# A change to a kernel

A Trainium2 kernel in raw Bass. Each change is traced through the code before it is run; then its result is given, and at the end why.

## The inputs

From the reference program:

~~~python
kernel_name = 'mk_cond_seq_d2_seqx_r8_4ff1f2'
~~~

The reference program's inputs, by name, type and shape:

~~~text
x: float32 [4, 256, 128]
itok_B_6_14: int32 [4]
condB_theta: float32 [4]
condB_phi: float32 [4]
L0_cond_ln_g: float32 [128]
L0_cond_ln_b: float32 [128]
L0_cond_subj_emb: float32 [32, 64]
L0_cond_hyp_w1: float32 [64, 128]
L0_cond_hyp_b1: float32 [128]
L0_cond_hyp_w2: float32 [128, 128]
L0_cond_hyp_b2: float32 [128]
L0_cond_sty_w1: float32 [128, 64]
L0_cond_sty_b1: float32 [64]
L0_cond_sty_w2: float32 [64, 256]
L0_cond_sty_b2: float32 [256]
L0_cond_router_w: float32 [128, 8]
L0_cond_exp_w1: float32 [8, 128, 512]
L0_cond_exp_b1: float32 [8, 512]
L0_cond_exp_w2: float32 [8, 512, 128]
L0_cond_exp_b2: float32 [8, 128]
~~~

## The kernel

This version passes the check below. Parts that the changes do not touch are left out, as marked.

~~~python
from contextlib import ExitStack
import concourse.bass as bass
from concourse import mybir
ALU = mybir.AluOpType
ACT = mybir.ActivationFunctionType
F32 = mybir.dt.float32
F32R = mybir.dt.float32r
I32 = mybir.dt.int32
U32 = mybir.dt.uint32
P = 128
B = 4
T = 256
D = 128
E = 8
FF = 512
C = FF // P
NT = B * T // P
HALF = 512
TH = HALF // P
N = B * T
SUBJECTS, SE, SH = 32, 64, 128
UNITS = 2 * C
PASS = 2 * UNITS
AHEAD = 3
GATE_AT = 1
WCOLS = FF + C * D
IDENT, PARTNER = 0, 128
(LN_G, LN_B, HYP_B1, HYP_B2, STY_B1, STY_BG, STY_BB) = range(256, 263)
ANGLE = 263
ROUTER = ANGLE + B
EXPERT_NO = ROUTER + E
EXP_B2 = EXPERT_NO + E
NPAR = EXP_B2 + E
HYP_W2, STY_W1, HYP_W1, STY_W2, SUBJ = 0, 128, 192, 320, 576
NSUB = 640
LN_EPS, TIME_EPS, GAMMA_EPS = 1e-5, 1e-8, 1e-8
TWO_PI_HI = 6.28125
TWO_PI_LO = 0.0019353071795864769
ROUND = 12582912.0
PI_BELOW = 3.1415925
HALF_PI = 1.5707963267948966
def moe_rotate(nc, x, itok, params, subnet, experts, biases, out):
    with ExitStack() as ctx:
        def sb(name, shape, dt=F32):
            return ctx.enter_context(nc.sbuf_tensor(name, shape, dt))
        def sem(name):
            return ctx.enter_context(nc.semaphore(name))
        par = sb("par", [P, NPAR])
        sub = sb("sub", [P, NSUB])
# ... lines 50 to 54 left out
        eps_ln, eps_time, one, half_pi = (consts[:, i:i + 1] for i in range(4))
        x_tok = sb("x_tok", [P, NT, D])
        z_tok = sb("z_tok", [P, NT, D])
        out_tok = sb("out_tok", [P, NT, D])
        tok_part = sb("tok_part", [P, NT, 6])
        tok_stat = sb("tok_stat", [P, NT, 2])
        tok_ln = sb("tok_ln", [P, NT])
        tok_guess = sb("tok_guess", [P, NT])
        tok_tmp = sb("tok_tmp", [P, 2, NT])
        tok_rstd = sb("tok_rstd", [P, NT])
        h = sb("h", [P, N])
        feat_part = sb("feat_part", [P, B, 6])
        feat_stat = sb("feat_stat", [P, B, 2])
        feat_ln = sb("feat_ln", [P, B])
        feat_guess = sb("feat_guess", [P, B])
# ... lines 70 to 73 left out
        x_hi = sb("x_hi", [P, N], F32R)
# ... lines 75 to 88 left out
        router_hi = sb("router_hi", [P, E], F32R)
        router_lo = sb("router_lo", [P, E], F32R)
# ... lines 91 to 97 left out
        gap_sum = sb("gap_sum", [P, NT])
        gates = sb("gates", [P, NT, 2])
        picked = sb("picked", [P, 2, NT, E])
        combine = sb("combine", [P, NT, E])
        combine_rows = sb("combine_rows", [E, N])
        w_raw = [sb(f"w_raw{i}", [P, WCOLS]) for i in range(2)]
        w_hi = [sb(f"w_hi{i}", [P, WCOLS], F32R) for i in range(2)]
        w_lo = [sb(f"w_lo{i}", [P, WCOLS], F32R) for i in range(2)]
        bias = [sb(f"bias{i}", [P, C]) for i in range(2)]
# ... lines 107 to 118 left out
        ps_hid = [ctx.enter_context(nc.psum_tensor(f"ps_hid{i}", [P, HALF], F32)) for i in range(4)]
        ps_out = [ctx.enter_context(nc.psum_tensor(f"ps_out{i}", [P, HALF], F32)) for i in range(2)]
        ps_aux = [ctx.enter_context(nc.psum_tensor(f"ps_aux{i}", [P, HALF], F32)) for i in range(2)]
        ps_final = [ps_aux, ps_hid[:2]]
        gate_dram = nc.dram_tensor("gate_dram", [E, N], F32, kind="Internal").ap()
        x_in = [sem(f"x_in{b}") for b in range(B)]
        par_in, sub_in, itok_in = sem("par_in"), sem("sub_in"), sem("itok_in")
        w_in = [sem(f"w_in{i}") for i in range(2)]
        bias_in = [sem(f"bias_in{i}") for i in range(2)]
        gate_in = [sem(f"gate_in{i}") for i in range(2)]
        gate_out = sem("gate_out")
        out_done = sem("out_done")
        pool_step = sem("pool_step")
        onehot_done, consts_done, angle_done, rotation_done = (
            sem("onehot_done"), sem("consts_done"), sem("angle_done"), sem("rotation_done"))
        w_lo0_done = sem("w_lo0_done")
        pe_raw, pe_z, pe_mlp = sem("pe_raw"), sem("pe_z"), sem("pe_mlp")
        pe_logit_rows, pe_logits, pe_gates, pe_final = (
            sem("pe_logit_rows"), sem("pe_logits"), sem("pe_gates"), sem("pe_final"))
        layer1_done, layer2_done = sem("layer1_done"), sem("layer2_done")
        raw_copied, mlp_copied = sem("raw_copied"), sem("mlp_copied")
        act_step = sem("act_step")
        tok_guessed, feat_guessed, h_done, x_hi_done = (
            sem("tok_guessed"), sem("feat_guessed"), sem("h_done"), sem("x_hi_done"))
        softplus_parts, gap_exp_done = sem("softplus_parts"), sem("gap_exp_done")
        logit_rows_copied, gates_copied = sem("logit_rows_copied"), sem("gates_copied")
        w_hi_done, w_lo_done = sem("w_hi_done"), sem("w_lo_done")
        last_gated, held_done = sem("last_gated"), sem("held_done")
        act_done, hi_done, lo_done = sem("act_done"), sem("hi_done"), sem("lo_done")
        trig_done, out_copied = sem("trig_done"), sem("out_copied")
        dve_step = sem("dve_step")
        styled = sem("styled")
        tok_stats, feat_stats, z_done, scaled_done, x_lo_done = (
            sem("tok_stats"), sem("feat_stats"), sem("z_done"), sem("scaled_done"), sem("x_lo_done"))
        router_done, logits_copied, gap_done, combine_done = (
            sem("router_done"), sem("logits_copied"), sem("gap_done"), sem("combine_done"))
        gated_done, acc_done = sem("gated_done"), sem("acc_done")
        x_view = x.rearrange("b (p j) d -> b p (j d)", p=P)
        out_view = out.rearrange("b (p j) d -> b p (j d)", p=P)
        ident = par[:, IDENT:IDENT + P]
        def w1(w, c):
            return w[:, c * P:(c + 1) * P]
        def w2(w, c):
            return w[:, FF + c * D:FF + (c + 1) * D]
        def half(a, n):
            return a[:, n * HALF:(n + 1) * HALF]
        block = ctx.enter_context(nc.Block())
        @block.sync
        def _(sp):
            for b in range(B):
                nc.sync.dma_start(x_tok[:, 2 * b:2 * b + 2, :].rearrange("p j d -> p (j d)"), x_view[b]).then_inc(x_in[b], 16)
            nc.sync.dma_start(w_raw[0][:], experts[0]).then_inc(w_in[0], 16)
            nc.sync.dma_start(bias[0][:], biases[0]).then_inc(bias_in[0], 16)
            nc.sync.dma_start(bias[1][:], biases[1]).then_inc(bias_in[1], 16)
            nc.sync.dma_start(w_raw[1][:], experts[1]).then_inc(w_in[1], 16)
            sp.wait_ge(gates_copied, 2)
            nc.sync.dma_start(gate_dram, combine_rows[:]).then_inc(gate_out, 16)
            sp.wait_ge(gate_out, 16)
            for e in (0, 1):
                nc.sync.dma_start(gate_all[e][:], gate_dram[e:e + 1, :].partition_broadcast(P)).then_inc(gate_in[e], 16)
            def prefetch(i, s, weights=True, more=True):
                e = 2 * i + s
                if more:
                    sp.wait_ge(act_done, UNITS * e)
                    nc.sync.dma_start(bias[1 - s][:], biases[bass.ds(e + 1, 1)].rearrange("e p c -> (e p) c")).then_inc(bias_in[1 - s], 16)
                    sp.wait_ge(gated_done, 2 * e)
                    nc.sync.dma_start(gate_all[1 - s][:], gate_dram[bass.ds(e + 1, 1), :].partition_broadcast(P)).then_inc(gate_in[1 - s], 16)
                if weights:
                    sp.wait_ge(w_lo_done, e + 1)
                    nc.sync.dma_start(w_raw[s][:], experts[bass.ds(e + 2, 1)].rearrange("e p c -> (e p) c")).then_inc(w_in[s], 16)
            prefetch(0, 0, more=False)
            prefetch(0, 1)
            with sp.Fori(1, 3) as i:
                prefetch(i, 0)
                prefetch(i, 1)
            prefetch(3, 0, weights=False)
            for b in (0, 1):
                sp.wait_ge(out_copied, b + 1)
                nc.sync.dma_start(out_view[b], out_tok[:, 2 * b:2 * b + 2, :].rearrange("p j d -> p (j d)")).then_inc(out_done, 16)
            sp.wait_ge(out_copied, 3)
            nc.sync.dma_start(out_view[2], out_tok[:, 4:6, :].rearrange("p j d -> p (j d)")).then_inc(out_done, 16)
            sp.wait_ge(out_done, 16 * B)
        @block.gpsimd
        def _(pool):
            steps = [0]
            def link(ins):
                steps[0] += 1
                ins.then_inc(pool_step, 1)
                pool.wait_ge(pool_step, steps[0])
            nc.gpsimd.dma_start(itok_i[:], itok.rearrange("(o b) -> o b", o=1).partition_broadcast(SUBJECTS)).then_inc(itok_in, 16)
            nc.gpsimd.memset(eps_ln, LN_EPS)
            nc.gpsimd.memset(eps_time, TIME_EPS)
            nc.gpsimd.memset(one, 1.0)
            nc.gpsimd.memset(half_pi, HALF_PI).then_inc(consts_done, 1)
            link(nc.gpsimd.iota(row_no[:], [[0, 1]], base=0, channel_multiplier=1, allow_small_or_imprecise_dtypes=True))
            pool.wait_ge(itok_in, 16)
            link(nc.gpsimd.tensor_copy(itok_f[:], itok_i[:]))
            nc.gpsimd.tensor_scalar(onehot[:], itok_f[:], row_no[:, 0:1], None, ALU.is_equal).then_inc(onehot_done, 1)
            pool.wait_ge(par_in, 16)
            a = par[:, ANGLE:ANGLE + B]
            link(nc.gpsimd.tensor_scalar(angle[:, 0, :], a, 0.15915494309189535, ROUND, ALU.mult, ALU.add))
            link(nc.gpsimd.tensor_scalar(angle[:, 0, :], angle[:, 0, :], ROUND, None, ALU.subtract))
            link(nc.gpsimd.tensor_scalar(angle[:, 1, :], angle[:, 0, :], TWO_PI_HI, None, ALU.mult))
            link(nc.gpsimd.tensor_scalar(angle[:, 2, :], angle[:, 0, :], TWO_PI_LO, None, ALU.mult))
            link(nc.gpsimd.tensor_tensor(angle[:, 3, :], a, angle[:, 1, :], ALU.subtract))
            link(nc.gpsimd.tensor_tensor(angle[:, 1, :], angle[:, 3, :], angle[:, 2, :], ALU.subtract))
            nc.gpsimd.tensor_scalar(angle[:, 0, :], angle[:, 1, :], PI_BELOW, -PI_BELOW, ALU.min, ALU.max).then_inc(angle_done, 1)
            pool.wait_ge(w_hi_done, 1)
            nc.gpsimd.tensor_tensor(w_lo[0][:], w_raw[0][:], w_hi[0][:].bitcast(F32), ALU.subtract).then_inc(w_lo_done, 1)
            pool.wait_ge(trig_done, 1)
            for b in range(B):
                nc.gpsimd.tensor_scalar(rot_tmp[:, 0, b, :], ident, cos_a[:, b:b + 1], None, ALU.mult)
                link(nc.gpsimd.tensor_scalar(rot_tmp[:, 1, b, :], par[:, PARTNER:PARTNER + D], sin_a[:, b:b + 1], None, ALU.mult))
            nc.gpsimd.tensor_tensor(rotation[:], rot_tmp[:, 0], rot_tmp[:, 1], ALU.add).then_inc(rotation_done, 1)
        @block.scalar
        def _(act):
            nc.scalar.dma_start(par[:], params).then_inc(par_in, 16)
            nc.scalar.dma_start(sub[:], subnet).then_inc(sub_in, 16)
            nc.scalar.preload_act_table_set("natural_log_exp_and_others")
            steps = [0]
            def link(ins):
                steps[0] += 1
                ins.then_inc(act_step, 1)
                act.wait_ge(act_step, steps[0])
            def copy_x_features(n):
                act.wait_ge(pe_raw, n + 1)
                nc.scalar.copy(acc[n][:], ps_aux[n][:]).then_inc(raw_copied, 1)
            def guess(n, stat, eps, ln, first, width, ready, done):
                act.wait_ge(ready, n + 1)
                s = slice(n * width, (n + 1) * width)
                link(nc.scalar.activation(ln[:, s], stat[:, s, 1], ACT.Ln, bias=eps))
                nc.scalar.activation(first[:, s], ln[:, s], ACT.Exp, scale=-0.5).then_inc(done, 1)
            def mlp(k, dst, rows, func, col):
                act.wait_ge(pe_mlp, k + 1)
                src = ps_hid[k // 5][0:rows, 8 * k:8 * k + B]
                if col is None:
                    ins = nc.scalar.copy(dst[:], src)
                else:
                    ins = nc.scalar.activation(dst[:], src, func, bias=par[0:rows, col:col + 1])
                ins.then_inc(mlp_copied, 1)
            def affine(n):
                act.wait_ge(pe_z, n + 1)
                nc.scalar.activation(half(h, n), ps_out[n][:], ACT.Identity, bias=par[:, LN_B:LN_B + 1],
                                     scale=par[:, LN_G:LN_G + 1]).then_inc(h_done, 1)
            def high_x(b):
                act.wait_ge(styled, b // 2 + 1)
                s = slice(b * T, (b + 1) * T)
                nc.scalar.activation(x_hi[:, s], h[:, s], ACT.Identity, bias=feat_shift[:, b:b + 1],
                                     scale=feat_scale[:, b:b + 1]).then_inc(x_hi_done, 1)
            act.wait_ge(consts_done, 1)
            act.wait_ge(par_in, 16)
            mlp(0, emb, SE, None, None)
            guess(0, tok_stat, eps_ln, tok_ln, tok_guess, TH, tok_stats, tok_guessed)
            mlp(1, hyp1, SH, ACT.Relu, HYP_B1)
            guess(1, tok_stat, eps_ln, tok_ln, tok_guess, TH, tok_stats, tok_guessed)
            mlp(2, hyp, SH, ACT.Identity, HYP_B2)
            mlp(3, sty1, SH // 2, ACT.Relu, STY_B1)
            affine(0)
            mlp(4, gamma_raw, P, ACT.Identity, STY_BG)
            mlp(5, beta, P, ACT.Identity, STY_BB)
            act.wait_ge(mlp_copied, 6)
            link(nc.scalar.activation(sp_abs[:], gamma_raw[:], ACT.Abs))
            link(nc.scalar.activation(sp_exp[:], sp_abs[:], ACT.Exp, scale=-1.0))
            nc.scalar.activation(sp_ln[:], sp_exp[:], ACT.Ln, bias=one).then_inc(softplus_parts, 1)
            guess(0, feat_stat, eps_time, feat_ln, feat_guess, 2, feat_stats, feat_guessed)
            act.wait_ge(w_in[0], 16)
            nc.scalar.copy(w_hi[0][:], w_raw[0][:]).then_inc(w_hi_done, 1)
            affine(1)
            high_x(0)
            high_x(1)
            copy_x_features(0)
            guess(1, feat_stat, eps_time, feat_ln, feat_guess, 2, feat_stats, feat_guessed)
            high_x(2)
            high_x(3)
            copy_x_features(1)
            def unit(i, k, first=False, split_next=True):
                s, q = k // UNITS, k % 4
                u = PASS * i + k
                if k % UNITS == 0:
                    act.wait_ge(bias_in[s], 16 * (i + 1))
                act.wait_ge(layer1_done, u + 1)
                b1 = bias[s][:, k % C:k % C + 1]
                if q != 3:
                    if not (first and k < 4):
                        act.wait_ge(layer2_done, u - 3)
                    nc.scalar.activation(hid_hi[q][:], ps_hid[q][:], ACT.Relu, bias=b1)
                if not (first and k < 4):
                    act.wait_ge(lo_done, u - 3)
                nc.scalar.activation(hid[q][:], ps_hid[q][:], ACT.Relu, bias=b1).then_inc(act_done, 1)
                if k % UNITS == 3 and split_next:
                    n = 1 - s
                    act.wait_ge(w_in[n], 16 * (i + 1 + s))
                    if not (first and s == 0):
                        act.wait_ge(layer2_done, PASS * i + s * UNITS)
                    nc.scalar.copy(w_hi[n][:], w_raw[n][:]).then_inc(w_hi_done, 1)
            for k in range(PASS):
                unit(0, k, first=True)
                if k < 2:
                    act.wait_ge(pe_logit_rows, k + 1)
                    nc.scalar.copy(half(logit_rows, k), ps_aux[k][0:E, :]).then_inc(logit_rows_copied, 1)
                if k in (5, 9):
                    n = k // 4 - 1
                    act.wait_ge(layer2_done, C * (n + 1))
                    nc.scalar.copy(held_out[n][:], ps_out[n][:]).then_inc(held_done, 1)
                if k == 3:
                    act.wait_ge(gap_done, 1)
                    nc.scalar.activation(gap_exp[:], gap[:], ACT.Exp).then_inc(gap_exp_done, 1)
                if k == 6:
                    for n in range(2):
                        act.wait_ge(pe_gates, n + 1)
                        nc.scalar.copy(half(combine_rows, n), ps_aux[n][0:E, :]).then_inc(gates_copied, 1)
                if k == 12:
                    act.wait_ge(angle_done, 1)
                    nc.scalar.activation(sin_a[:], angle[:, 0, :], ACT.Sin)
                    link(nc.scalar.activation(angle[:, 1, :], angle[:, 0, :], ACT.Abs))
# ... lines 334 to 346 left out
        def _(dve):
            steps = [0]
            def link(ins):
                steps[0] += 1
                ins.then_inc(dve_step, 1)
                dve.wait_ge(dve_step, steps[0])
            def token_stats(tiles):
                for t in tiles:
                    if t % 2 == 0:
                        dve.wait_ge(x_in[t // 2], 16)
                    ins = nc.vector.bn_stats(tok_part[:, t, :], x_tok[:, t, :])
                return ins
            def join_token_stats(n):
                for t in range(n * TH, (n + 1) * TH):
                    ins = nc.vector.bn_aggr(tok_stat[:, t, :], tok_part[:, t, :])
                ins.then_inc(tok_stats, 1)
            def refine(n, stat, eps, first, tmp, width, guessed):
                s = slice(n * width, (n + 1) * width)
                dve.wait_ge(guessed, n + 1)
                link(nc.vector.scalar_tensor_tensor(tmp[:, 0, s], stat[:, s, 1], eps, first[:, s], ALU.add, ALU.mult))
                return nc.vector.scalar_tensor_tensor(tmp[:, 1, s], tmp[:, 0, s], -0.5, first[:, s], ALU.mult, ALU.mult)
            def normalise(n):
                link(refine(n, tok_stat, eps_ln, tok_guess, tok_tmp, TH, tok_guessed))
                s = slice(n * TH, (n + 1) * TH)
                link(nc.vector.scalar_tensor_tensor(tok_rstd[:, s], tok_tmp[:, 1, s], 1.5, tok_guess[:, s], ALU.add, ALU.mult))
                for t in range(n * TH, (n + 1) * TH):
                    ins = nc.vector.tensor_scalar(z_tok[:, t, :], x_tok[:, t, :], tok_stat[:, t, 0:1], tok_rstd[:, t:t + 1],
                                                  ALU.subtract, ALU.mult)
                ins.then_inc(z_done, 1)
            def feature_stats(n):
                dve.wait_ge(h_done, n + 1)
                for b in (2 * n, 2 * n + 1):
                    ins = nc.vector.bn_stats(feat_part[:, b, :], h[:, b * T:(b + 1) * T])
                link(ins)
                for b in (2 * n, 2 * n + 1):
                    ins = nc.vector.bn_aggr(feat_stat[:, b, :], feat_part[:, b, :])
                ins.then_inc(feat_stats, 1)
            def style(n):
                s = slice(2 * n, 2 * n + 2)
                dve.wait_ge(feat_guessed, n + 1)
                nc.vector.scalar_tensor_tensor(feat_tmp[:, 2, s], gamma[:, s], GAMMA_EPS, feat_guess[:, s], ALU.add, ALU.mult).then_inc(dve_step, 1)
                steps[0] += 1
                refined = refine(n, feat_stat, eps_time, feat_guess, feat_tmp, 2, feat_guessed)
                steps[0] += 1
                refined.then_inc(dve_step, 1)
                link(nc.vector.tensor_tensor(feat_tmp[:, 3, s], feat_stat[:, s, 0], feat_tmp[:, 2, s], ALU.mult))
                nc.vector.scalar_tensor_tensor(feat_tmp[:, 4, s], feat_tmp[:, 1, s], 1.5, feat_tmp[:, 3, s], ALU.add, ALU.mult)
                link(nc.vector.scalar_tensor_tensor(feat_scale[:, s], feat_tmp[:, 1, s], 1.5, feat_tmp[:, 2, s], ALU.add, ALU.mult))
                nc.vector.tensor_tensor(feat_shift[:, s], beta[:, s], feat_tmp[:, 4, s], ALU.subtract).then_inc(styled, 1)
                dve.wait_ge(styled, n + 1)
                for b in (2 * n, 2 * n + 1):
                    c = slice(b * T, (b + 1) * T)
                    nc.vector.tensor_scalar(scaled[:, c], h[:, c], feat_scale[:, b:b + 1], feat_shift[:, b:b + 1],
                                            ALU.mult, ALU.add).then_inc(scaled_done, 1)
            def low_x(n):
                for b in (2 * n, 2 * n + 1):
                    c = slice(b * T, (b + 1) * T)
                    dve.wait_ge(x_hi_done, b + 1)
                    dve.wait_ge(scaled_done, b + 1)
                    ins = nc.vector.tensor_tensor(x_lo[:, c], scaled[:, c], x_hi[:, c].bitcast(F32), ALU.subtract)
                ins.then_inc(x_lo_done, 1)
            link(token_stats(range(0, 4)))
            join_token_stats(0)
            token_stats(range(4, 6))
            normalise(0)
            link(token_stats(range(6, 8)))
            join_token_stats(1)
            normalise(1)
            feature_stats(0)
            dve.wait_ge(softplus_parts, 1)
            link(nc.vector.tensor_scalar(sp_one[:], sp_exp[:], 1.0, None, ALU.add))
            link(nc.vector.scalar_tensor_tensor(sp_err[:], sp_one[:], -1.0, sp_exp[:], ALU.add, ALU.subtract))
            link(nc.vector.tensor_tensor(sp_log1p[:], sp_ln[:], sp_err[:], ALU.subtract))
            link(nc.vector.scalar_tensor_tensor(gamma[:], gamma_raw[:], 0.0, sp_log1p[:], ALU.max, ALU.add))
            style(0)
            low_x(0)
            feature_stats(1)
            dve.wait_ge(par_in, 16)
            link(nc.vector.tensor_copy(router_hi[:], par[:, ROUTER:ROUTER + E]))
            nc.vector.tensor_tensor(router_lo[:], par[:, ROUTER:ROUTER + E], router_hi[:].bitcast(F32), ALU.subtract).then_inc(router_done, 1)
            style(1)
            low_x(1)
            def pick_experts():
                dve.wait_ge(pe_logits, 1)
                link(nc.vector.tensor_copy(logits[:].rearrange("p t e -> p (t e)"), ps_aux[0][:, 0:NT * E]))
                for t in range(NT):
# ... lines 433 to 444 left out
            def weigh_experts():
# ... lines 446 to 449 left out
                for j in range(2):
                    ins = nc.vector.tensor_tensor(picked[:, j], picked[:, j], gates[:, :, j:j + 1].to_broadcast([P, NT, E]), ALU.mult)
                link(ins)
                nc.vector.tensor_tensor(combine[:], picked[:, 0], picked[:, 1], ALU.add).then_inc(combine_done, 1)
            def gate_output(i, g, held=False):
                s, n = g // 2, g % 2
                if held:
                    dve.wait_ge(held_done, g + 1)
                else:
                    dve.wait_ge(layer2_done, PASS * i + C * (g + 1))
                if n == 0:
                    dve.wait_ge(gate_in[s], 16 * (i + 1))
                nc.vector.scalar_tensor_tensor(gated[n][:], held_out[n][:] if held else ps_out[n][:], par[:, bass.ds(EXP_B2 + 2 * i + s, 1)],
                                               half(gate_all[s], n), ALU.add, ALU.mult).then_inc(gated_done, 1)
# ... lines 464 to 467 left out
            def unit(i, k, first=False, split_next=True):
                s, q = k // UNITS, k % 4
                u = PASS * i + k
                dve.wait_ge(act_done, u + 1)
                if not (first and k < 4):
                    dve.wait_ge(layer2_done, u - 3)
                if q == 3:
                    nc.vector.tensor_copy(hid_hi[q][:], hid[q][:]).then_inc(hi_done, 1)
                    dve.wait_ge(hi_done, 4 * i + k // 4 + 1)
                nc.vector.tensor_tensor(hid_lo[q][:], hid[q][:], hid_hi[q][:].bitcast(F32), ALU.subtract).then_inc(lo_done, 1)
                if k % UNITS == 4 and split_next:
                    n = 1 - s
                    dve.wait_ge(w_hi_done, 2 * i + s + 2)
                    nc.vector.tensor_tensor(w_lo[n][:], w_raw[n][:], w_hi[n][:].bitcast(F32), ALU.subtract).then_inc(w_lo_done, 1)
            def group_end(i, k):
                i, g = (i, k // 4 - 1) if k >= 4 else (i - 1, 3)
                if k % 4 == GATE_AT:
                    gate_output(i, g)
                if k % 4 == GATE_AT + 1:
                    add_output(i, g)
            for k in range(PASS):
                unit(0, k, first=True)
# ... lines 490 to 511 left out
            for j in range(2):
                c = slice(j * T, (j + 1) * T)
                nc.vector.scalar_tensor_tensor(gated[1][:, c], ps_out[1][:, c], par[:, EXP_B2 + E - 1:EXP_B2 + E],
                                               gate_all[1][:, HALF + j * T:HALF + (j + 1) * T], ALU.add, ALU.mult).then_inc(last_gated, 1)
        @block.tensor
        def _(pe):
            def raw_transposes(n):
                for b in (2 * n, 2 * n + 1):
                    pe.wait_ge(x_in[b], 16)
                for j in range(TH):
                    ins = nc.tensor.transpose(ps_aux[n][:, j * P:(j + 1) * P], x_tok[:, n * TH + j, :], ident)
                ins.then_inc(pe_raw, 1)
            def z_transposes(n):
                pe.wait_ge(z_done, n + 1)
                for j in range(TH):
                    ins = nc.tensor.transpose(ps_out[n][:, j * P:(j + 1) * P], z_tok[:, n * TH + j, :], ident)
                ins.then_inc(pe_z, 1)
            def mlp(k, rows, weight, moving, need):
                if need:
                    pe.wait_ge(mlp_copied, need)
                nc.tensor.matmul(ps_hid[k // 5][0:rows, 8 * k:8 * k + B], weight, moving, start=True, stop=True).then_inc(pe_mlp, 1)
            def split_product(out_, hi, lo, moving_hi, moving_lo, start, stop):
# ... lines 534 to 536 left out
            def logit_rows_of(n):
                pe.wait_ge(x_lo_done, n + 1)
                pe.wait_ge(raw_copied, n + 1)
                split_product(ps_aux[n][0:E, :], router_hi[:], router_lo[:], half(x_hi, n), half(x_lo, n), True, True).then_inc(pe_logit_rows, 1)
# ... lines 541 to 544 left out
                ins.then_inc(pe_logits, 1)
            def gate_transposes():
                pe.wait_ge(combine_done, 1)
                for n in range(2):
                    for j in range(TH):
                        ins = nc.tensor.transpose(ps_aux[n][0:E, j * P:(j + 1) * P], combine[:, n * TH + j, :], ident)
                    ins.then_inc(pe_gates, 1)
            def layer1(i, k, first=False):
                kk = k % PASS
                s, n, c, q = kk // UNITS, kk // C % 2, kk % C, kk % 4
                u = PASS * i + k
                if kk % UNITS == 0:
                    pe.wait_ge(w_lo_done, 2 * i + k // UNITS + 1)
                if first and k == 4:
                    pe.wait_ge(x_lo_done, 2)
                if not (first and k < 4):
                    pe.wait_ge(act_done, u - 3)
                split_product(ps_hid[q][:], w1(w_hi[s], c), w1(w_lo[s], c), half(x_hi, n), half(x_lo, n), True, True).then_inc(layer1_done, 1)
            def layer2(i, k, first=False):
                s, n, c, q = k // UNITS, k // C % 2, k % C, k % 4
                pe.wait_ge(lo_done, PASS * i + k + 1)
                if c == 0 and first and k >= UNITS:
                    pe.wait_ge(held_done, k // C - 1)
                if c == 0 and not first:
                    pe.wait_ge(gated_done, 4 * i + k // C - 1)
                split_product(ps_out[n][:], w2(w_hi[s], c), w2(w_lo[s], c), hid_hi[q][:], hid_lo[q][:], c == 0, c == C - 1).then_inc(layer2_done, 1)
            def final(n, last):
                src = gated[1] if last else acc[n]
                if not last:
                    pe.wait_ge(rotation_done, 1)
                    pe.wait_ge(acc_done, 15 - n)
                for j in range(TH):
                    b = (n * TH + j) // 2
                    if last and j % 2 == 0:
                        pe.wait_ge(last_gated, j // 2 + 1)
                    ins = nc.tensor.matmul(ps_final[n][j // 2][:, j % 2 * D:(j % 2 + 1) * D], src[:, j * P:(j + 1) * P],
                                           rotation[:, b, :], start=n == 0 or not last and j % 2 == 0,
                                           stop=last or n == 0, skip_group_check=n == 1)
                    if j % 2 and (last or n == 0):
                        ins.then_inc(pe_final, 1)
            pe.wait_ge(par_in, 16)
            pe.wait_ge(onehot_done, 1)
            pe.wait_ge(sub_in, 16)
            mlp(0, SE, sub[0:SUBJECTS, SUBJ:SUBJ + SE], onehot[:], 0)
            raw_transposes(0)
            mlp(1, SH, sub[0:SE, HYP_W1:HYP_W1 + SH], emb[:], 1)
            mlp(2, SH, sub[:, HYP_W2:HYP_W2 + SH], hyp1[:], 2)
            mlp(3, SH // 2, sub[:, STY_W1:STY_W1 + SH // 2], hyp[:], 3)
            z_transposes(0)
            raw_transposes(1)
            mlp(4, P, sub[0:SH // 2, STY_W2:STY_W2 + D], sty1[:], 4)
            mlp(5, P, sub[0:SH // 2, STY_W2 + D:STY_W2 + 2 * D], sty1[:], 4)
            z_transposes(1)
            pe.wait_ge(router_done, 1)
            pe.wait_ge(mlp_copied, 6)
            for k in range(AHEAD):
                layer1(0, k, first=True)
                if k == 0:
                    logit_rows_of(0)
            for k in range(PASS):
                layer1(0, k + AHEAD, first=True)
                if k == 0:
                    logit_rows_of(1)
                    pe.wait_ge(h_done, 2)
                layer2(0, k, first=True)
                if k == 1:
                    logit_transposes()
# ... lines 612 to 618 left out
                if k + AHEAD < PASS:
                    layer1(3, k + AHEAD)
                layer2(3, k)
            final(0, False)
            final(1, False)
            final(1, True)
def _pack(inputs):
    import numpy as np
# ... lines 627 to 642 left out
    subnet = np.zeros((P, NSUB), np.float32)
# ... lines 644 to 654 left out
def kernel(**inputs):
# ... lines 656 to 660 left out
    for name, a in _pack(inputs).items():
        arrays["in_" + name] = a
        args[name] = nc.dram_tensor("in_" + name, a.shape, mybir.dt.from_np(a.dtype), kind="ExternalInput").ap()
    args["out"] = nc.dram_tensor("out_y", (B, T, D), mybir.dt.from_np(np.dtype("float32")), kind="ExternalOutput").ap()
# ... lines 665 to 668 left out
~~~

## The check

Each version is built for the chip and then run in the instruction-level simulator with its race detector on. The run must end, and the outputs must be finite and agree with the reference within bounds. A version can fail by a data race, a semaphore race, a deadlock, NaN or inf, wrong values, a read of memory that it has not written, or a refusal by the build. The simulator fills memory that was never written with NaN and refuses most reads of bytes that still belong to an earlier tile. The race detector takes semaphore waits and drains, with what follows from them, as order. Queue order serves between TensorE's matmuls and transposes, except in the row-tile case below; on another engine it does not order a compute instruction's write after an earlier compute instruction's read, whatever the distance. It also counts as data races, when nothing orders them, two engines on one PSUM bank and 32-partition quadrant, reads included; two matmuls from different row tiles of one tiling mode into one bank and quadrant; and two Pool instructions in which different Q7 cores both read or both write the same 16 partitions, the cores being counted from each operand's start partition. A wait on an engine's compute instruction covers its earlier compute instructions. Most reads of SBUF or PSUM bytes last written under another tensor's name are refused, padding included.

## Change 1, to the kernel above

~~~diff
--- before.py
+++ after.py
@@ -22,7 +22,8 @@
 UNITS = 2 * C
 PASS = 2 * UNITS
 AHEAD = 3
-GATE_AT = 1
+GATE_AT = 2
+GATES_AT = 8
 WCOLS = FF + C * D
 IDENT, PARTNER = 0, 128
 (LN_G, LN_B, HYP_B1, HYP_B2, STY_B1, STY_BG, STY_BB) = range(256, 263)
@@ -98,8 +99,8 @@
         gap_sum = sb("gap_sum", [P, NT])
         gates = sb("gates", [P, NT, 2])
         picked = sb("picked", [P, 2, NT, E])
-        combine = sb("combine", [P, NT, E])
-        combine_rows = sb("combine_rows", [E, N])
+        combine = sb("combine", [P, E, NT])
+        combine_rows = sb("combine_rows", [E * NT, P])
         w_raw = [sb(f"w_raw{i}", [P, WCOLS]) for i in range(2)]
         w_hi = [sb(f"w_hi{i}", [P, WCOLS], F32R) for i in range(2)]
         w_lo = [sb(f"w_lo{i}", [P, WCOLS], F32R) for i in range(2)]
@@ -120,8 +121,9 @@
         ps_out = [ctx.enter_context(nc.psum_tensor(f"ps_out{i}", [P, HALF], F32)) for i in range(2)]
         ps_aux = [ctx.enter_context(nc.psum_tensor(f"ps_aux{i}", [P, HALF], F32)) for i in range(2)]
         ps_final = [ps_aux, ps_hid[:2]]
+        ps_z = [*ps_out, *ps_hid[2:]]
         gate_dram = nc.dram_tensor("gate_dram", [E, N], F32, kind="Internal").ap()
-        x_in = [sem(f"x_in{b}") for b in range(B)]
+        x_in = [sem(f"x_in{n}") for n in range(2)]
         par_in, sub_in, itok_in = sem("par_in"), sem("sub_in"), sem("itok_in")
         w_in = [sem(f"w_in{i}") for i in range(2)]
         bias_in = [sem(f"bias_in{i}") for i in range(2)]
@@ -131,7 +133,8 @@
         pool_step = sem("pool_step")
         onehot_done, consts_done, angle_done, rotation_done = (
             sem("onehot_done"), sem("consts_done"), sem("angle_done"), sem("rotation_done"))
-        w_lo0_done = sem("w_lo0_done")
+        w_hi0_done, w_hi1_done, w_lo_first = sem("w_hi0_done"), sem("w_hi1_done"), sem("w_lo_first")
+        tok_refined, z_by_dve, z_by_pool = sem("tok_refined"), sem("z_by_dve"), sem("z_by_pool")
         pe_raw, pe_z, pe_mlp = sem("pe_raw"), sem("pe_z"), sem("pe_mlp")
         pe_logit_rows, pe_logits, pe_gates, pe_final = (
             sem("pe_logit_rows"), sem("pe_logits"), sem("pe_gates"), sem("pe_final"))
@@ -148,12 +151,11 @@
         trig_done, out_copied = sem("trig_done"), sem("out_copied")
         dve_step = sem("dve_step")
         styled = sem("styled")
-        tok_stats, feat_stats, z_done, scaled_done, x_lo_done = (
-            sem("tok_stats"), sem("feat_stats"), sem("z_done"), sem("scaled_done"), sem("x_lo_done"))
+        tok_stats, feat_stats, scaled_done, x_lo_done = (
+            sem("tok_stats"), sem("feat_stats"), sem("scaled_done"), sem("x_lo_done"))
         router_done, logits_copied, gap_done, combine_done = (
             sem("router_done"), sem("logits_copied"), sem("gap_done"), sem("combine_done"))
         gated_done, acc_done = sem("gated_done"), sem("acc_done")
-        x_view = x.rearrange("b (p j) d -> b p (j d)", p=P)
         out_view = out.rearrange("b (p j) d -> b p (j d)", p=P)
         ident = par[:, IDENT:IDENT + P]
         def w1(w, c):
@@ -165,18 +167,19 @@
         block = ctx.enter_context(nc.Block())
         @block.sync
         def _(sp):
-            for b in range(B):
-                nc.sync.dma_start(x_tok[:, 2 * b:2 * b + 2, :].rearrange("p j d -> p (j d)"), x_view[b]).then_inc(x_in[b], 16)
+            for n in range(2):
+                nc.sync.dma_start(x_tok[:, n * TH:(n + 1) * TH, :].rearrange("p (b j) d -> p b (j d)", b=2),
+                                  x[2 * n:2 * n + 2].rearrange("b (p j) d -> p b (j d)", p=P)).then_inc(x_in[n], 16)
             nc.sync.dma_start(w_raw[0][:], experts[0]).then_inc(w_in[0], 16)
             nc.sync.dma_start(bias[0][:], biases[0]).then_inc(bias_in[0], 16)
             nc.sync.dma_start(bias[1][:], biases[1]).then_inc(bias_in[1], 16)
             nc.sync.dma_start(w_raw[1][:], experts[1]).then_inc(w_in[1], 16)
-            sp.wait_ge(gates_copied, 2)
-            nc.sync.dma_start(gate_dram, combine_rows[:]).then_inc(gate_out, 16)
+            sp.wait_ge(gates_copied, 1)
+            nc.sync.dma_start(gate_dram.rearrange("e (t p) -> (e t) p", p=P), combine_rows[:]).then_inc(gate_out, 16)
             sp.wait_ge(gate_out, 16)
             for e in (0, 1):
                 nc.sync.dma_start(gate_all[e][:], gate_dram[e:e + 1, :].partition_broadcast(P)).then_inc(gate_in[e], 16)
-            def prefetch(i, s, weights=True, more=True):
+            def prefetch(i, s, weights=True, more=True, first=False):
                 e = 2 * i + s
                 if more:
                     sp.wait_ge(act_done, UNITS * e)
@@ -184,10 +187,13 @@
                     sp.wait_ge(gated_done, 2 * e)
                     nc.sync.dma_start(gate_all[1 - s][:], gate_dram[bass.ds(e + 1, 1), :].partition_broadcast(P)).then_inc(gate_in[1 - s], 16)
                 if weights:
-                    sp.wait_ge(w_lo_done, e + 1)
+                    if first:
+                        sp.wait_ge(w_lo_first, e + 1)
+                    else:
+                        sp.wait_ge(w_lo_done, e - 1)
                     nc.sync.dma_start(w_raw[s][:], experts[bass.ds(e + 2, 1)].rearrange("e p c -> (e p) c")).then_inc(w_in[s], 16)
-            prefetch(0, 0, more=False)
-            prefetch(0, 1)
+            prefetch(0, 0, more=False, first=True)
+            prefetch(0, 1, first=True)
             with sp.Fori(1, 3) as i:
                 prefetch(i, 0)
                 prefetch(i, 1)
@@ -214,6 +220,23 @@
             pool.wait_ge(itok_in, 16)
             link(nc.gpsimd.tensor_copy(itok_f[:], itok_i[:]))
             nc.gpsimd.tensor_scalar(onehot[:], itok_f[:], row_no[:, 0:1], None, ALU.is_equal).then_inc(onehot_done, 1)
+            def normalise(b, n):
+                if b % 2:
+                    pool.wait_ge(tok_refined, n + 1)
+                for t in (2 * b, 2 * b + 1):
+                    ins = nc.gpsimd.tensor_scalar(z_tok[:, t, :], x_tok[:, t, :], tok_stat[:, t, 0:1], tok_rstd[:, t:t + 1],
+                                                  ALU.subtract, ALU.mult)
+                ins.then_inc(z_by_pool, 1)
+            normalise(1, 0)
+            pool.wait_ge(w_hi0_done, 1)
+            nc.gpsimd.tensor_tensor(w_lo[0][:], w_raw[0][:], w_hi[0][:].bitcast(F32), ALU.subtract).then_inc(w_lo_first, 1)
+            pool.wait_ge(tok_refined, 2)
+            normalise(2, 1)
+            normalise(3, 1)
+            pool.wait_ge(w_in[1], 16)
+            nc.gpsimd.tensor_copy(w_hi[1][:], w_raw[1][:]).then_inc(w_hi1_done, 1)
+            pool.wait_ge(w_hi1_done, 1)
+            nc.gpsimd.tensor_tensor(w_lo[1][:], w_raw[1][:], w_hi[1][:].bitcast(F32), ALU.subtract).then_inc(w_lo_first, 1)
             pool.wait_ge(par_in, 16)
             a = par[:, ANGLE:ANGLE + B]
             link(nc.gpsimd.tensor_scalar(angle[:, 0, :], a, 0.15915494309189535, ROUND, ALU.mult, ALU.add))
@@ -223,8 +246,6 @@
             link(nc.gpsimd.tensor_tensor(angle[:, 3, :], a, angle[:, 1, :], ALU.subtract))
             link(nc.gpsimd.tensor_tensor(angle[:, 1, :], angle[:, 3, :], angle[:, 2, :], ALU.subtract))
             nc.gpsimd.tensor_scalar(angle[:, 0, :], angle[:, 1, :], PI_BELOW, -PI_BELOW, ALU.min, ALU.max).then_inc(angle_done, 1)
-            pool.wait_ge(w_hi_done, 1)
-            nc.gpsimd.tensor_tensor(w_lo[0][:], w_raw[0][:], w_hi[0][:].bitcast(F32), ALU.subtract).then_inc(w_lo_done, 1)
             pool.wait_ge(trig_done, 1)
             for b in range(B):
                 nc.gpsimd.tensor_scalar(rot_tmp[:, 0, b, :], ident, cos_a[:, b:b + 1], None, ALU.mult)
@@ -232,8 +253,8 @@
             nc.gpsimd.tensor_tensor(rotation[:], rot_tmp[:, 0], rot_tmp[:, 1], ALU.add).then_inc(rotation_done, 1)
         @block.scalar
         def _(act):
+            nc.scalar.dma_start(sub[:], subnet).then_inc(sub_in, 16)
             nc.scalar.dma_start(par[:], params).then_inc(par_in, 16)
-            nc.scalar.dma_start(sub[:], subnet).then_inc(sub_in, 16)
             nc.scalar.preload_act_table_set("natural_log_exp_and_others")
             steps = [0]
             def link(ins):
@@ -256,9 +277,9 @@
                 else:
                     ins = nc.scalar.activation(dst[:], src, func, bias=par[0:rows, col:col + 1])
                 ins.then_inc(mlp_copied, 1)
-            def affine(n):
-                act.wait_ge(pe_z, n + 1)
-                nc.scalar.activation(half(h, n), ps_out[n][:], ACT.Identity, bias=par[:, LN_B:LN_B + 1],
+            def affine(b):
+                act.wait_ge(pe_z, b + 1)
+                nc.scalar.activation(h[:, b * T:(b + 1) * T], ps_z[b][:, 0:T], ACT.Identity, bias=par[:, LN_B:LN_B + 1],
                                      scale=par[:, LN_G:LN_G + 1]).then_inc(h_done, 1)
             def high_x(b):
                 act.wait_ge(styled, b // 2 + 1)
@@ -266,14 +287,16 @@
                 nc.scalar.activation(x_hi[:, s], h[:, s], ACT.Identity, bias=feat_shift[:, b:b + 1],
                                      scale=feat_scale[:, b:b + 1]).then_inc(x_hi_done, 1)
             act.wait_ge(consts_done, 1)
+            guess(0, tok_stat, eps_ln, tok_ln, tok_guess, TH, tok_stats, tok_guessed)
             act.wait_ge(par_in, 16)
             mlp(0, emb, SE, None, None)
-            guess(0, tok_stat, eps_ln, tok_ln, tok_guess, TH, tok_stats, tok_guessed)
             mlp(1, hyp1, SH, ACT.Relu, HYP_B1)
+            copy_x_features(0)
             guess(1, tok_stat, eps_ln, tok_ln, tok_guess, TH, tok_stats, tok_guessed)
             mlp(2, hyp, SH, ACT.Identity, HYP_B2)
+            affine(0)
             mlp(3, sty1, SH // 2, ACT.Relu, STY_B1)
-            affine(0)
+            affine(1)
             mlp(4, gamma_raw, P, ACT.Identity, STY_BG)
             mlp(5, beta, P, ACT.Identity, STY_BB)
             act.wait_ge(mlp_copied, 6)
@@ -281,16 +304,15 @@
             link(nc.scalar.activation(sp_exp[:], sp_abs[:], ACT.Exp, scale=-1.0))
             nc.scalar.activation(sp_ln[:], sp_exp[:], ACT.Ln, bias=one).then_inc(softplus_parts, 1)
             guess(0, feat_stat, eps_time, feat_ln, feat_guess, 2, feat_stats, feat_guessed)
-            act.wait_ge(w_in[0], 16)
-            nc.scalar.copy(w_hi[0][:], w_raw[0][:]).then_inc(w_hi_done, 1)
-            affine(1)
+            copy_x_features(1)
             high_x(0)
             high_x(1)
-            copy_x_features(0)
-            guess(1, feat_stat, eps_time, feat_ln, feat_guess, 2, feat_stats, feat_guessed)
-            high_x(2)
-            high_x(3)
-            copy_x_features(1)
+            affine(2)
+            affine(3)
+            def second_half():
+                guess(1, feat_stat, eps_time, feat_ln, feat_guess, 2, feat_stats, feat_guessed)
+                high_x(2)
+                high_x(3)
             def unit(i, k, first=False, split_next=True):
                 s, q = k // UNITS, k % 4
                 u = PASS * i + k
@@ -305,28 +327,28 @@
                 if not (first and k < 4):
                     act.wait_ge(lo_done, u - 3)
                 nc.scalar.activation(hid[q][:], ps_hid[q][:], ACT.Relu, bias=b1).then_inc(act_done, 1)
-                if k % UNITS == 3 and split_next:
+                if k % UNITS == 3 and split_next and not (first and s == 0):
                     n = 1 - s
                     act.wait_ge(w_in[n], 16 * (i + 1 + s))
-                    if not (first and s == 0):
-                        act.wait_ge(layer2_done, PASS * i + s * UNITS)
+                    act.wait_ge(layer2_done, PASS * i + s * UNITS)
                     nc.scalar.copy(w_hi[n][:], w_raw[n][:]).then_inc(w_hi_done, 1)
             for k in range(PASS):
                 unit(0, k, first=True)
+                if k == 0:
+                    second_half()
                 if k < 2:
                     act.wait_ge(pe_logit_rows, k + 1)
                     nc.scalar.copy(half(logit_rows, k), ps_aux[k][0:E, :]).then_inc(logit_rows_copied, 1)
-                if k in (5, 9):
+                if k in (7, 11):
                     n = k // 4 - 1
                     act.wait_ge(layer2_done, C * (n + 1))
                     nc.scalar.copy(held_out[n][:], ps_out[n][:]).then_inc(held_done, 1)
                 if k == 3:
                     act.wait_ge(gap_done, 1)
                     nc.scalar.activation(gap_exp[:], gap[:], ACT.Exp).then_inc(gap_exp_done, 1)
-                if k == 6:
-                    for n in range(2):
-                        act.wait_ge(pe_gates, n + 1)
-                        nc.scalar.copy(half(combine_rows, n), ps_aux[n][0:E, :]).then_inc(gates_copied, 1)
+                if k == GATES_AT:
+                    act.wait_ge(pe_gates, 1)
+                    nc.scalar.copy(combine_rows[:], ps_aux[1][0:E * NT, 0:P]).then_inc(gates_copied, 1)
                 if k == 12:
                     act.wait_ge(angle_done, 1)
                     nc.scalar.activation(sin_a[:], angle[:, 0, :], ACT.Sin)
@@ -352,8 +374,8 @@
                 dve.wait_ge(dve_step, steps[0])
             def token_stats(tiles):
                 for t in tiles:
-                    if t % 2 == 0:
-                        dve.wait_ge(x_in[t // 2], 16)
+                    if t % TH == 0:
+                        dve.wait_ge(x_in[t // TH], 16)
                     ins = nc.vector.bn_stats(tok_part[:, t, :], x_tok[:, t, :])
                 return ins
             def join_token_stats(n):
@@ -365,17 +387,19 @@
                 dve.wait_ge(guessed, n + 1)
                 link(nc.vector.scalar_tensor_tensor(tmp[:, 0, s], stat[:, s, 1], eps, first[:, s], ALU.add, ALU.mult))
                 return nc.vector.scalar_tensor_tensor(tmp[:, 1, s], tmp[:, 0, s], -0.5, first[:, s], ALU.mult, ALU.mult)
-            def normalise(n):
+            def token_rstd(n):
                 link(refine(n, tok_stat, eps_ln, tok_guess, tok_tmp, TH, tok_guessed))
                 s = slice(n * TH, (n + 1) * TH)
-                link(nc.vector.scalar_tensor_tensor(tok_rstd[:, s], tok_tmp[:, 1, s], 1.5, tok_guess[:, s], ALU.add, ALU.mult))
-                for t in range(n * TH, (n + 1) * TH):
+                nc.vector.scalar_tensor_tensor(tok_rstd[:, s], tok_tmp[:, 1, s], 1.5, tok_guess[:, s], ALU.add, ALU.mult).then_inc(tok_refined, 1)
+            def normalise(b):
+                dve.wait_ge(tok_refined, b // 2 + 1)
+                for t in (2 * b, 2 * b + 1):
                     ins = nc.vector.tensor_scalar(z_tok[:, t, :], x_tok[:, t, :], tok_stat[:, t, 0:1], tok_rstd[:, t:t + 1],
                                                   ALU.subtract, ALU.mult)
-                ins.then_inc(z_done, 1)
+                ins.then_inc(z_by_dve, 1)
             def feature_stats(n):
-                dve.wait_ge(h_done, n + 1)
                 for b in (2 * n, 2 * n + 1):
+                    dve.wait_ge(h_done, b + 1)
                     ins = nc.vector.bn_stats(feat_part[:, b, :], h[:, b * T:(b + 1) * T])
                 link(ins)
                 for b in (2 * n, 2 * n + 1):
@@ -407,12 +431,17 @@
                 ins.then_inc(x_lo_done, 1)
             link(token_stats(range(0, 4)))
             join_token_stats(0)
-            token_stats(range(4, 6))
+            link(token_stats(range(4, 8)))
+            token_rstd(0)
             normalise(0)
-            link(token_stats(range(6, 8)))
             join_token_stats(1)
-            normalise(1)
+            dve.wait_ge(w_in[0], 16)
+            nc.vector.tensor_copy(w_hi[0][:], w_raw[0][:]).then_inc(w_hi0_done, 1)
+            dve.wait_ge(par_in, 16)
+            link(nc.vector.tensor_copy(router_hi[:], par[:, ROUTER:ROUTER + E]))
+            nc.vector.tensor_tensor(router_lo[:], par[:, ROUTER:ROUTER + E], router_hi[:].bitcast(F32), ALU.subtract).then_inc(router_done, 1)
             feature_stats(0)
+            token_rstd(1)
             dve.wait_ge(softplus_parts, 1)
             link(nc.vector.tensor_scalar(sp_one[:], sp_exp[:], 1.0, None, ALU.add))
             link(nc.vector.scalar_tensor_tensor(sp_err[:], sp_one[:], -1.0, sp_exp[:], ALU.add, ALU.subtract))
@@ -421,9 +450,6 @@
             style(0)
             low_x(0)
             feature_stats(1)
-            dve.wait_ge(par_in, 16)
-            link(nc.vector.tensor_copy(router_hi[:], par[:, ROUTER:ROUTER + E]))
-            nc.vector.tensor_tensor(router_lo[:], par[:, ROUTER:ROUTER + E], router_hi[:].bitcast(F32), ALU.subtract).then_inc(router_done, 1)
             style(1)
             low_x(1)
             def pick_experts():
@@ -450,7 +476,7 @@
                 for j in range(2):
                     ins = nc.vector.tensor_tensor(picked[:, j], picked[:, j], gates[:, :, j:j + 1].to_broadcast([P, NT, E]), ALU.mult)
                 link(ins)
-                nc.vector.tensor_tensor(combine[:], picked[:, 0], picked[:, 1], ALU.add).then_inc(combine_done, 1)
+                nc.vector.tensor_tensor(combine[:].rearrange("p e t -> p t e"), picked[:, 0], picked[:, 1], ALU.add).then_inc(combine_done, 1)
             def gate_output(i, g, held=False):
                 s, n = g // 2, g % 2
                 if held:
@@ -475,15 +501,15 @@
                     nc.vector.tensor_copy(hid_hi[q][:], hid[q][:]).then_inc(hi_done, 1)
                     dve.wait_ge(hi_done, 4 * i + k // 4 + 1)
                 nc.vector.tensor_tensor(hid_lo[q][:], hid[q][:], hid_hi[q][:].bitcast(F32), ALU.subtract).then_inc(lo_done, 1)
-                if k % UNITS == 4 and split_next:
+                if k % UNITS == 4 and split_next and not (first and s == 0):
                     n = 1 - s
-                    dve.wait_ge(w_hi_done, 2 * i + s + 2)
+                    dve.wait_ge(w_hi_done, 2 * i + s)
                     nc.vector.tensor_tensor(w_lo[n][:], w_raw[n][:], w_hi[n][:].bitcast(F32), ALU.subtract).then_inc(w_lo_done, 1)
             def group_end(i, k):
                 i, g = (i, k // 4 - 1) if k >= 4 else (i - 1, 3)
                 if k % 4 == GATE_AT:
                     gate_output(i, g)
-                if k % 4 == GATE_AT + 1:
+                if k % 4 == 3:
                     add_output(i, g)
             for k in range(PASS):
                 unit(0, k, first=True)
@@ -516,15 +542,17 @@
         @block.tensor
         def _(pe):
             def raw_transposes(n):
-                for b in (2 * n, 2 * n + 1):
-                    pe.wait_ge(x_in[b], 16)
+                pe.wait_ge(x_in[n], 16)
                 for j in range(TH):
                     ins = nc.tensor.transpose(ps_aux[n][:, j * P:(j + 1) * P], x_tok[:, n * TH + j, :], ident)
                 ins.then_inc(pe_raw, 1)
-            def z_transposes(n):
-                pe.wait_ge(z_done, n + 1)
-                for j in range(TH):
-                    ins = nc.tensor.transpose(ps_out[n][:, j * P:(j + 1) * P], z_tok[:, n * TH + j, :], ident)
+            def z_transposes(b):
+                if b == 0:
+                    pe.wait_ge(z_by_dve, 1)
+                else:
+                    pe.wait_ge(z_by_pool, b)
+                for j in range(2):
+                    ins = nc.tensor.transpose(ps_z[b][:, j * P:(j + 1) * P], z_tok[:, 2 * b + j, :], ident)
                 ins.then_inc(pe_z, 1)
             def mlp(k, rows, weight, moving, need):
                 if need:
@@ -545,16 +573,16 @@
                 ins.then_inc(pe_logits, 1)
             def gate_transposes():
                 pe.wait_ge(combine_done, 1)
-                for n in range(2):
-                    for j in range(TH):
-                        ins = nc.tensor.transpose(ps_aux[n][0:E, j * P:(j + 1) * P], combine[:, n * TH + j, :], ident)
-                    ins.then_inc(pe_gates, 1)
+                nc.tensor.transpose(ps_aux[1][0:E * NT, 0:P], combine[:].rearrange("p e t -> p (e t)"), ident).then_inc(pe_gates, 1)
             def layer1(i, k, first=False):
                 kk = k % PASS
                 s, n, c, q = kk // UNITS, kk // C % 2, kk % C, kk % 4
                 u = PASS * i + k
                 if kk % UNITS == 0:
-                    pe.wait_ge(w_lo_done, 2 * i + k // UNITS + 1)
+                    if first and k < PASS:
+                        pe.wait_ge(w_lo_first, s + 1)
+                    else:
+                        pe.wait_ge(w_lo_done, 2 * i + k // UNITS - 1)
                 if first and k == 4:
                     pe.wait_ge(x_lo_done, 2)
                 if not (first and k < 4):
@@ -572,6 +600,7 @@
                 src = gated[1] if last else acc[n]
                 if not last:
                     pe.wait_ge(rotation_done, 1)
+                    pe.wait_ge(act_done, E * UNITS)
                     pe.wait_ge(acc_done, 15 - n)
                 for j in range(TH):
                     b = (n * TH + j) // 2
@@ -582,22 +611,27 @@
                                            stop=last or n == 0, skip_group_check=n == 1)
                     if j % 2 and (last or n == 0):
                         ins.then_inc(pe_final, 1)
-            pe.wait_ge(par_in, 16)
             pe.wait_ge(onehot_done, 1)
             pe.wait_ge(sub_in, 16)
             mlp(0, SE, sub[0:SUBJECTS, SUBJ:SUBJ + SE], onehot[:], 0)
+            pe.wait_ge(par_in, 16)
             raw_transposes(0)
             mlp(1, SH, sub[0:SE, HYP_W1:HYP_W1 + SH], emb[:], 1)
             mlp(2, SH, sub[:, HYP_W2:HYP_W2 + SH], hyp1[:], 2)
+            z_transposes(0)
+            z_transposes(1)
             mlp(3, SH // 2, sub[:, STY_W1:STY_W1 + SH // 2], hyp[:], 3)
-            z_transposes(0)
             raw_transposes(1)
             mlp(4, P, sub[0:SH // 2, STY_W2:STY_W2 + D], sty1[:], 4)
             mlp(5, P, sub[0:SH // 2, STY_W2 + D:STY_W2 + 2 * D], sty1[:], 4)
-            z_transposes(1)
+            z_transposes(2)
+            z_transposes(3)
             pe.wait_ge(router_done, 1)
             pe.wait_ge(mlp_copied, 6)
+            pe.wait_ge(x_lo_done, 1)
             for k in range(AHEAD):
+                if k == 2:
+                    pe.wait_ge(h_done, B)
                 layer1(0, k, first=True)
                 if k == 0:
                     logit_rows_of(0)
@@ -605,7 +639,6 @@
                 layer1(0, k + AHEAD, first=True)
                 if k == 0:
                     logit_rows_of(1)
-                    pe.wait_ge(h_done, 2)
                 layer2(0, k, first=True)
                 if k == 1:
                     logit_transposes()
@@ -619,8 +652,9 @@
                 if k + AHEAD < PASS:
                     layer1(3, k + AHEAD)
                 layer2(3, k)
+                if k == PASS - 2:
+                    final(1, False)
             final(0, False)
-            final(1, False)
             final(1, True)
 def _pack(inputs):
     import numpy as np
~~~

### Trace

1. Hunks in order.
- Constants: `GATE_AT` 2, `GATES_AT` 8.
- `combine` becomes [P,E,NT], `combine_rows` [64,128].
- `ps_z` = ps_out0, ps_out1, ps_hid2, ps_hid3; `x_in` has two semaphores.
- New semaphores `w_hi0_done`, `w_hi1_done`, `w_lo_first`, `tok_refined`, `z_by_dve`, `z_by_pool`; `z_done` and `x_view` removed.
- SP: two x loads; `gates_copied` 1; new `gate_dram` view; prefetch waits renumbered.
- Pool: normalises b=1,2,3; writes `w_lo[0]`, `w_hi[1]`, `w_lo[1]`.
- ACT: DMA order swapped; `affine` per b; prologue reordered; `second_half` after unit 0; split skipped for first s=0; held copies at k=7,11; one gate copy at k=8.
- DVE: `token_rstd`, `normalise(0)`, `w_hi[0]` copy, router moved up; `feature_stats(0)` before `token_rstd(1)`; `w_hi_done` renumbered; `group_end`.
- PE: transposes per b, one gate transpose into ps_aux1, layer1 waits, `act_done` in `final`, `h_done` wait moved, `final(1, False)` moved into the loop.

2. Does the prologue close a cycle? PE order: mlp0, raw0, mlp1, mlp2, z0, z1, mlp3, raw1, mlp4, mlp5, z2, z3. ACT order: guess tok0, mlp0, mlp1, copy0, guess tok1, mlp2, affine0, mlp3, affine1, mlp4, mlp5, softplus, guess feat0, copy1, high0, high1, affine2, affine3.
- z1 needs `z_by_pool` 1, which needs `tok_refined` 1, which needs guess tok0, ACT's first work.
- guess tok1 needs `join_token_stats(1)`, which precedes `feature_stats(0)`.
- `feature_stats(0)` needs `h_done` 1,2, so `pe_z` 2, already reached.
- `token_rstd(1)` follows, then Pool normalise 2,3, PE z2,z3, ACT affine2,3.
- high0 needs `styled` 1, which needs softplus and guess feat0, both earlier on ACT.
Every wait points backwards.

3. Loop start. PE waits `x_lo_done` 1 (low_x(0), needs high0,1), runs layer1(0), `logit_rows_of(0)`, layer1(1), `h_done` 4, layer1(2), layer1(3), then `logit_rows_of(1)` needing `x_lo_done` 2. That needs high2,3 in `second_half`, after ACT unit 0, which needs only `layer1_done` 1 from PE. `second_half` needs `feat_stats` 2 (`h_done` 4) and `styled` 2 (its own guess). ACT then waits `pe_logit_rows` 1, already posted. The chain resolves.

4. Semaphore renumbering. `w_lo_first`: 1 for expert 0, 2 for expert 1, both from Pool. `w_hi_done` now first increments at i=0,s=1 (expert 2), so expert m gives m-1. DVE waits `2*i+s`: (0,1) gives 1 for expert 2; (1,0) gives 2 for expert 3; (3,0) gives 6 for expert 7. PE `w_lo_done`: i=0,k=16 gives 1 (expert 2); i=1,k=8 gives 2; i=3,k=8 gives 6. SP `e-1`: e=2 needs 1, meaning expert 2's raw buffer is consumed; e=5 needs 4 (expert 5). With `first`, e=0 waits `w_lo_first` 1: Pool's read is done and it followed `w_hi0_done`, so the DVE read is too. e=1 waits 2, covering both Pool reads. Each of these semaphores now has one incrementing engine, and all counts match.

5. Pool `normalise(2,1)` skips its inner wait, but `pool.wait_ge(tok_refined, 2)` stands directly before. `tok_stat` for tiles 4..7 is ordered through `tok_stats`, guess, `tok_refined`; `x_tok` through DVE's `x_in` waits. All Pool operands are SBUF starting at partition 0, so each Q7 core keeps its own 16 partitions. `w_lo[0]`'s read of `w_raw[0]` follows DVE's `w_in[0]` wait through `w_hi0_done`. The Pool `tensor_copy` into float32r `w_hi[1]` is a new op and dtype pairing on Pool; the Trainium skill does not say whether it is legal, so a small build risk remains.

6. PSUM banks in the prologue.
- ps_hid0: mlp k+1 waits `mlp_copied` k+1 for k up to 3; mlp5 is in ps_hid1. Interleaved z transposes use other banks.
- ps_hid2: written by z2, read by affine2, rewritten by layer1(0,2) after `h_done` 4. ps_hid3 likewise by layer1(0,3), later on PE.
- ps_hid0/1 for layer1(0,0),(0,1): `pe.wait_ge(mlp_copied, 6)`.
- ps_out0/1: affine0,1 before layer2(0,0), covered by the moved `h_done` 4 wait.
- ps_aux0/1: copy_x_features before logit rows, via `raw_copied`.

7. The gate transpose writes ps_aux1[0:64, 0:128]. Earlier reader: the ACT logit-row copy at k=1. It precedes the `gap_exp` activation, which `combine_done` depends on if weigh_experts waits `gap_exp_done`; that line is left out. It no longer touches ps_aux0. Layout: transposed row e*8+t, column p lands at `gate_dram[e, t*128+p]`, the token order of `h` (b*256+j*128+p with t=2b+j). ps_aux1's ACT read at k=8 precedes `final` through `act_done` 64.

8. Can later held copies deadlock? ACT at k=7 waits `layer2_done` 4. layer2(0,3) needs `lo_done` 4 and PE layer1(6), needing `act_done` 3: available. layer2(0,8) waits `held_done` 1, posted after unit 7. ACT k=8 waits `pe_gates` 1; the position of `gate_transposes` is left out (lines 612 to 618, unchanged and previously sufficient for k=6). ACT k=11 waits `layer2_done` 8, fine. layer2(0,12) waits `held_done` 2. PE before that issues layer1(15), needing `act_done` 12, posted in unit 11. Unit 11 needs `layer2_done` none (q=3), `lo_done` 8, and at k%8==3 `layer2_done` 8 and `w_in[0]` 32, which needs SP past `gates_copied` 1 (k=8). Unit 10 needs `layer2_done` 7. No printed wait needs layer2(0,8) before held copy 0. The DVE positions of the held `gate_output` calls are left out; if DVE called `gate_output(0,0,held)` before unit 7, it would only block `lo_done`; ACT unit 7 needs `lo_done` 4, and unit 11 needs `lo_done` 8. Gates already required `gate_in` after k=6, so those calls sit late, but their exact place cannot be checked.

9. `GATE_AT` 2: gate for group g at k=4(g+1)+2 waits `layer2_done` 4(g+1), already reachable. PE layer2 with c=0 at k=8 waits `gated_done` 4i+1 (group 0), posted at DVE k=6; DVE unit 8 comes after. `add_output` directly after `gate_output`'s next unit at k%4==3; in the baseline it was one unit later too. `add_output` is left out.

10. `final(1, False)` after layer2(3,14). It waits `act_done` 64, so all ACT reads of ps_hid0,1 are finished; unit 63 needs layer1(63), issued at k=12. It waits `acc_done` 14: the 14th add is group (3,1), at DVE k=11, which needs only `layer2_done` 56. It reads `acc[1]`; the last group goes through `gated[1]`, so `acc[1]` is final. layer2(3,15) then accumulates in ps_out1, a bank apart from ps_hid0,1, so the `start` bits do not interfere. `final(0, False)` uses ps_aux and waits `acc_done` 15, group (3,2), in left-out DVE lines. `final(1, True)` accumulates with start false: j=0 clears the bank and writes, j=1 finds bits clear and overwrites, as in the earlier order. `pe_final` order unchanged.

11. `x_hi` half 0 for layer1(0,0) is now ordered by `x_lo_done` 1, since `w_hi_done` no longer carries it; low_x waits `x_hi_done`. `h` reads by ACT high0 follow `styled`. `ident` for raw0 follows `par_in`; mlp0 needs only `sub`, `onehot`. The x DMA is a 3-D pattern with partition first and contiguous 256-element runs.

12. No printed line yields a race, cycle or miscount. The riskiest new access is layer1(0,2) overwriting ps_hid2 after affine2, closed by `pe.wait_ge(h_done, B)`. Residual risk lies in the Pool float32r write and in left-out DVE and PE placements relative to the later held copies. A pass is forecast.

Verdict before the run: it passes the check (chance of passing: 66 in 100).

### Result

The version passed the check.

## Why change 1 passed

A near version failed with a data race:

~~~text
RaceCondition: Single-core race (core 0)
READ(x_hi) without proper synchronization with prior op WRITE(x_hi) which is Activation instruction #22, but this READ is only synchronized with Activation instructions through #15.
Prior Instruction I-245 : ACT Activation wait:S[styled]>=1 out=[dt.float32r@x_hi_set:[[1024, 128], [1, 256]]] in=[dt.float32@h_set:[[1024, 128], [1, 256]], dt.float32@feat_shift_set:[[4, 128], [1, 1]], dt.float32@feat_scale_set:[[4, 128], [1, 1]], 0] func=ActivationFunctionType.Identity  update:S[x_hi_done]++1
[cut]
~~~

From that version to this one:

~~~diff
--- before.py
+++ after.py
@@ -629,4 +629,5 @@
             pe.wait_ge(router_done, 1)
             pe.wait_ge(mlp_copied, 6)
+            pe.wait_ge(x_lo_done, 1)
             for k in range(AHEAD):
                 if k == 2:
~~~

The weakest place is the first read of `x_hi` by PE. `layer1(0, 0, first=True)` reads `half(x_hi, 0)` and `half(x_lo, 0)`, and its only own wait is now `w_lo_first` 1. Change 1 makes that come from Pool after DVE's early `w_hi[0]` copy, a chain with no tie to `high_x`. Change 1 also moves the increment of `router_done` ahead of `low_x(0)`, so `pe.wait_ge(router_done, 1)` no longer covers the read. The deciding rule comes from the check: a cross-engine read needs a semaphore chain from the write. The added `pe.wait_ge(x_lo_done, 1)` supplies it: `low_x(0)` waits `x_hi_done` 1 and 2, writes `x_lo`, then increments `x_lo_done`.

Without that line PE's last ACT link is `pe.wait_ge(mlp_copied, 6)`. The message fits: I-245 waits `styled>=1`, writes 256 float32r columns of `x_hi` and increments `x_hi_done`, so it is `high_x`, Activation #22, while the read is synchronized only through #15. The reader is cut from the message; by the code it is in `layer1(0, 0)`, the only reader of `x_hi` that the added wait newly covers. `logit_rows_of(0)` waits `x_lo_done` 1 too, but one call too late. On a chip that race would likely feed stale `x_hi` to the matmul (not run).

The trace in hindsight. Step 11 decided it: "`x_hi` half 0 for layer1(0,0) is now ordered by `x_lo_done` 1". Its aside "since `w_hi_done` no longer carries it" is false: in the earlier kernel the `w_hi[0]` copy preceded `high_x(0)` on ACT, so `w_hi_done` 1 never covered `x_hi`; the order there came from `pe.wait_ge(router_done, 1)`, because DVE incremented `router_done` after `low_x(0)`. Step 12 ranked the ps_hid2 overwrite riskiest; the near run points to the `x_hi` read. Step 10 gives "j=0 clears the bank and writes, j=1 finds bits clear and overwrites" to `final(1, True)`, where `start` is false for every j and nothing is cleared; it describes `final(1, False)`. Steps 7 to 10 rested partly on left-out lines. The pass settles, for the build and simulator, the Pool float32r copy (step 5) and the placements of `gate_transposes` and the held `gate_output` calls (step 8).

To carry over. When a prologue is reordered and a semaphore that gates the first matmul of a loop is replaced or is incremented earlier, list each operand of that matmul and find a wait chain from its writer. A wait on the same data that comes one call later in the queue does not cover the earlier read.
